# Completion waits for the last resid and x3 stores moved from the end of their own phase into the phase that follows

A Trainium2 kernel in raw Bass, reviewed for correctness before it was run.

## The reference

~~~python
import numpy as np
import jax
import jax.numpy as jnp
def _softmax(x, axis=-1):
    return jax.nn.softmax(x, axis=axis)
def _gelu(x):
    return jax.nn.gelu(x, approximate=True)
def _silu(x):
    return jax.nn.silu(x)
def _sigmoid(x):
    return jax.nn.sigmoid(x)
def _layernorm(x, axis=-1, eps=1e-05):
    m = jnp.mean(x, axis=axis, keepdims=True)
    v = jnp.var(x, axis=axis, keepdims=True)
    return (x - m) / jnp.sqrt(v + eps)
def _scatter_add(tgt, idx, src, axis=0):
    return tgt.at[idx].add(src)
def _segment_sum(src, seg, n):
    return jax.ops.segment_sum(src, seg, n)
kernel_name = 'mk_macaron_d1_jaxref_r8_80d7d2'
def setup_inputs(seed: int=0):
    np.random.seed(seed)
    _w = jnp.asarray
    def _L0_attn_setup():
        import jax, jax.numpy as jnp
        import numpy as np
        DIM = 128
        HEADS = 16
        HEAD_DIM = DIM // HEADS
        B, N = (4, 512)
        key = jax.random.key(seed)
        ks = jax.random.split(key, 9)
        s = 1.0 / np.sqrt(DIM)
        return {'x': jax.random.normal(ks[0], (B, N, DIM), dtype=jnp.float32), 'Wq': jax.random.uniform(ks[1], (DIM, DIM), jnp.float32, -s, s), 'bq': jax.random.uniform(ks[2], (DIM,), jnp.float32, -s, s), 'Wk': jax.random.uniform(ks[3], (DIM, DIM), jnp.float32, -s, s), 'bk': jax.random.uniform(ks[4], (DIM,), jnp.float32, -s, s), 'Wv': jax.random.uniform(ks[5], (DIM, DIM), jnp.float32, -s, s), 'bv': jax.random.uniform(ks[6], (DIM,), jnp.float32, -s, s), 'Wp': jax.random.uniform(ks[7], (DIM, DIM), jnp.float32, -s, s), 'bp': jax.random.uniform(ks[8], (DIM,), jnp.float32, -s, s)}
    _L0_attn_in = _L0_attn_setup()
    def _L0_ffn_setup():
        import jax, jax.numpy as jnp
        import numpy as np
        DIM = 128
        INTER = 176
        N_EXPERTS = 16
        TOPK = 2
        N_SHARED = 2
        SHARED_INTER = N_SHARED * INTER
        ROUTE_SCALE = 1.0
        key = jax.random.key(seed)
        ks = jax.random.split(key, 16)
        s = 0.02
        return {'x': jax.random.normal(ks[0], (2, 256, DIM), dtype=jnp.float32), 'gate_w': jax.random.normal(ks[1], (DIM, N_EXPERTS), dtype=jnp.float32) * s, 'gate_b': jnp.zeros((N_EXPERTS,), dtype=jnp.float32), 'w1': jax.random.normal(ks[2], (N_EXPERTS, DIM, INTER), dtype=jnp.float32) * s, 'b1': jnp.zeros((N_EXPERTS, INTER), dtype=jnp.float32), 'w3': jax.random.normal(ks[3], (N_EXPERTS, DIM, INTER), dtype=jnp.float32) * s, 'b3': jnp.zeros((N_EXPERTS, INTER), dtype=jnp.float32), 'w2': jax.random.normal(ks[4], (N_EXPERTS, INTER, DIM), dtype=jnp.float32) * s, 'b2': jnp.zeros((N_EXPERTS, DIM), dtype=jnp.float32), 'sw1': jax.random.normal(ks[5], (DIM, SHARED_INTER), dtype=jnp.float32) * s, 'sb1': jax.random.normal(ks[6], (SHARED_INTER,), dtype=jnp.float32) * s, 'sw3': jax.random.normal(ks[7], (DIM, SHARED_INTER), dtype=jnp.float32) * s, 'sb3': jax.random.normal(ks[8], (SHARED_INTER,), dtype=jnp.float32) * s, 'sw2': jax.random.normal(ks[9], (SHARED_INTER, DIM), dtype=jnp.float32) * s, 'sb2': jax.random.normal(ks[10], (DIM,), dtype=jnp.float32) * s}
    _L0_ffn_in = _L0_ffn_setup()
    _d = {'L0_attn_x': _L0_attn_in['x'], 'L0_attn_Wq': _L0_attn_in['Wq'], 'L0_attn_bq': _L0_attn_in['bq'], 'L0_attn_Wk': _L0_attn_in['Wk'], 'L0_attn_bk': _L0_attn_in['bk'], 'L0_attn_Wv': _L0_attn_in['Wv'], 'L0_attn_bv': _L0_attn_in['bv'], 'L0_attn_Wp': _L0_attn_in['Wp'], 'L0_attn_bp': _L0_attn_in['bp'], 'L0_ffn_gate_w': _L0_ffn_in['gate_w'], 'L0_ffn_gate_b': _L0_ffn_in['gate_b'], 'L0_ffn_w1': _L0_ffn_in['w1'], 'L0_ffn_b1': _L0_ffn_in['b1'], 'L0_ffn_w3': _L0_ffn_in['w3'], 'L0_ffn_b3': _L0_ffn_in['b3'], 'L0_ffn_w2': _L0_ffn_in['w2'], 'L0_ffn_b2': _L0_ffn_in['b2'], 'L0_ffn_sw1': _L0_ffn_in['sw1'], 'L0_ffn_sb1': _L0_ffn_in['sb1'], 'L0_ffn_sw3': _L0_ffn_in['sw3'], 'L0_ffn_sb3': _L0_ffn_in['sb3'], 'L0_ffn_sw2': _L0_ffn_in['sw2'], 'L0_ffn_sb2': _L0_ffn_in['sb2']}
    _x0 = _d['L0_attn_x']
    _d['L0_attn_x'] = jax.random.normal(jax.random.fold_in(jax.random.key(seed), 1), (8, 1024, 128), dtype=_x0.dtype)
    del _x0
    return _d
def reference(L0_attn_x, L0_attn_Wq, L0_attn_bq, L0_attn_Wk, L0_attn_bk, L0_attn_Wv, L0_attn_bv, L0_attn_Wp, L0_attn_bp, L0_ffn_gate_w, L0_ffn_gate_b, L0_ffn_w1, L0_ffn_b1, L0_ffn_w3, L0_ffn_b3, L0_ffn_w2, L0_ffn_b2, L0_ffn_sw1, L0_ffn_sb1, L0_ffn_sw3, L0_ffn_sb3, L0_ffn_sw2, L0_ffn_sb2):
    def _L0_attn_ref(x, Wq, bq, Wk, bk, Wv, bv, Wp, bp):
        import jax, jax.numpy as jnp
        import numpy as np
        DIM = 128
        HEADS = 16
        HEAD_DIM = DIM // HEADS
        B, N = (4, 512)
        b, n, d = x.shape
        q = x @ Wq + bq
        k = x @ Wk + bk
        v = x @ Wv + bv
        split = lambda t: t.reshape(b, n, HEADS, HEAD_DIM).transpose(0, 2, 1, 3)
        q, k, v = (split(q), split(k), split(v))
        q = jax.nn.elu(q) + 1.0
        k = jax.nn.elu(k) + 1.0
        kv = jnp.einsum('bhnd,bhnf->bhdf', k, v)
        out = jnp.einsum('bhnd,bhdf->bhnf', q, kv)
        out = out.transpose(0, 2, 1, 3).reshape(b, n, d)
        return out @ Wp + bp
    def _L0_ffn_ref(x, gate_w, gate_b, w1, b1, w3, b3, w2, b2, sw1, sb1, sw3, sb3, sw2, sb2):
        import jax, jax.numpy as jnp
        import numpy as np
        DIM = 128
        INTER = 176
        N_EXPERTS = 16
        TOPK = 2
        N_SHARED = 2
        SHARED_INTER = N_SHARED * INTER
        ROUTE_SCALE = 1.0
        shape = x.shape
        xf = x.reshape(-1, DIM)
        logits = xf @ gate_w + gate_b
        scores = jax.nn.softmax(logits.astype(jnp.float32), axis=-1)
        top_vals, top_idx = jax.lax.top_k(scores, TOPK)
        weights = (top_vals * ROUTE_SCALE).astype(x.dtype)
        cw = (jax.nn.one_hot(top_idx, N_EXPERTS, dtype=x.dtype) * weights[..., None]).sum(axis=1)
        h = jnp.einsum('td,edh->teh', xf, w1) + b1
        g = jnp.einsum('td,edh->teh', xf, w3) + b3
        a = jax.nn.silu(h) * g
        y = jnp.einsum('teh,ehd,te->td', a, w2, cw) + cw @ b2
        z = jax.nn.silu(xf @ sw1 + sb1) * (xf @ sw3 + sb3) @ sw2 + sb2
        return (y + z).reshape(shape)
    x = L0_attn_x
    x = x + 0.5 * _L0_ffn_ref(_layernorm(x, axis=-1), L0_ffn_gate_w, L0_ffn_gate_b, L0_ffn_w1, L0_ffn_b1, L0_ffn_w3, L0_ffn_b3, L0_ffn_w2, L0_ffn_b2, L0_ffn_sw1, L0_ffn_sb1, L0_ffn_sw3, L0_ffn_sb3, L0_ffn_sw2, L0_ffn_sb2)
    x = x + _L0_attn_ref(_layernorm(x, axis=-1), L0_attn_Wq, L0_attn_bq, L0_attn_Wk, L0_attn_bk, L0_attn_Wv, L0_attn_bv, L0_attn_Wp, L0_attn_bp)
    x = x + 0.5 * _L0_ffn_ref(_layernorm(x, axis=-1), L0_ffn_gate_w, L0_ffn_gate_b, L0_ffn_w1, L0_ffn_b1, L0_ffn_w3, L0_ffn_b3, L0_ffn_w2, L0_ffn_b2, L0_ffn_sw1, L0_ffn_sb1, L0_ffn_sw3, L0_ffn_sb3, L0_ffn_sw2, L0_ffn_sb2)
    return x
_drawn_inputs = setup_inputs
def setup_inputs(seed=0):
    import zlib
    import numpy as np
    out = dict(_drawn_inputs(seed))
    spreads = {'L0_ffn_gate_b': (0.0, 0.469),
     'L0_ffn_b1': (0.0, 0.8),
     'L0_ffn_b3': (0.0, 0.8),
     'L0_ffn_b2': (0.0, 0.349)}
    factors = {'L0_attn_bq': 4.821,
     'L0_attn_bk': 4.215,
     'L0_attn_bp': 200.0,
     'L0_ffn_gate_w': 8.0,
     'L0_ffn_w1': 8.0,
     'L0_ffn_w3': 8.0,
     'L0_ffn_w2': 8.0,
     'L0_ffn_sw1': 8.0,
     'L0_ffn_sb1': 8.0,
     'L0_ffn_sw3': 8.0,
     'L0_ffn_sb3': 8.0,
     'L0_ffn_sw2': 8.0}
    for name, (base, spread) in spreads.items():
        noise = np.random.default_rng([zlib.crc32(name.encode()), seed]).standard_normal(out[name].shape)
        drawn = base * np.exp(spread * noise) if base else spread * noise
        out[name] = jnp.asarray(drawn.astype(out[name].dtype))
    for name, factor in factors.items():
        out[name] = (out[name] * factor).astype(out[name].dtype)
    return out
~~~

## The kernel before

This version passed the check below.

Parts that the change does not touch are left out, as marked.

~~~python
from contextlib import ExitStack, contextmanager
import concourse.bass as bass
from concourse import mybir
F32 = mybir.dt.float32
F32R = mybir.dt.float32r
BF16 = mybir.dt.bfloat16
I32 = mybir.dt.int32
U32 = mybir.dt.uint32
ACT = mybir.ActivationFunctionType
ALU = mybir.AluOpType
AX = mybir.AxisListType.X
ds = bass.ds
P = 128
D = 128
HEAD_DIM = 8
E = 16
INTER = 176
UP = 2 * INTER
SH = 352
GROUPS = 8
GT = 8
TILES = GROUPS * GT
TOKENS = TILES * P
K_TOP = 2
SLOT_TILES = TOKENS * K_TOP // P + E
PAIRS = SLOT_TILES // 2
ROW = D + 2
CHUNK = 4
CHUNKS = TILES // CHUNK
FEAT = [(0, 128), (128, 128), (256, 96)]
A0 = 96
A1 = INTER - A0
EPS = 1e-5
RING = 8
SENT_EARLY = 3
REGION = TOKENS + P
RTILES = REGION // P
PADS = 2 * E
XS_ROWS = E * REGION + PADS * P
MAGIC = float(3 << 22)
@contextmanager
def phase(nc):
    sems = []
    def sem(name):
        sems.append(nc.alloc_semaphore(name=name))
# ... lines 46 to 49 left out
def wait(eng, sem, value):
    if not (isinstance(value, int) and value <= 0):
        eng.wait_ge(sem, value)
def build(nc, x, wq, bq, wk, bk, wv, bv, wp, bp, gate_w, gate_b, w1, b1, w3, b3, w2, b2,
          sw1, sb1, sw3, sb3, sw2, sb2, out, xs_dram, ys_dram, resid, x3, xhat_t):
    top = ExitStack()
    with top:
        def sb(name, shape, dt=F32, ctx=top):
            return ctx.enter_context(nc.sbuf_tensor(name, shape, dt))
        def ps(name, shape, ctx, dt=F32):
            return ctx.enter_context(nc.psum_tensor(name, shape, dt))
        def sem(name):
            return top.enter_context(nc.semaphore(name))
        class W:
            pass
        k = W()
        k.w13h, k.w13l = sb("w13h", [P, E * UP], F32R), sb("w13l", [P, E * UP], F32R)
        k.w2hl = sb("w2hl", [A0 + 1, 2, E, 2 * D], F32R)
        k.b13 = sb("b13", [33, E * UP], F32R)
        k.sw13h, k.sw13l = sb("sw13h", [P, 2 * SH], F32R), sb("sw13l", [P, 2 * SH], F32R)
        k.sw2hl = sb("sw2hl", [P, 3, 2 * D], F32R)
        k.sb13 = sb("sb13", [P, 2, 3])
        k.wq, k.wkv, k.wp = sb("wq_s", [P, D]), sb("wkv_s", [P, 2 * D]), sb("wp_s", [P, D])
        k.bkvp = sb("bkvp", [33, 6 * D], F32R)
        k.bq = sb("bq_s", [P, 1])
        k.gw, k.gb = sb("gw_s", [P, E]), sb("gb_s", [P, E])
        k.ident = sb("ident", [P, P])
        k.onesr = sb("onesr", [33, P], F32R)
        k.tri, k.onesb = sb("tri", [P, P], BF16), sb("onesb", [P, P], BF16)
        k.blockdiag = sb("blockdiag", [P, P])
        k.iota_e, k.ones_e = sb("iota_e", [P, E]), sb("ones_e", [P, E])
        k.iota_j = sb("iota_j", [P, 2])
        k.region = sb("region", [P, E])
        k.nhalf = sb("nhalf", [P, GT])
        k.tile_expert = sb("tile_expert", [1, SLOT_TILES], I32)
        k.tile_at = sb("tile_at", [1, SLOT_TILES], I32)
        k.pad_at = sb("pad_at", [1, E], I32)
        k.zero, k.pad_tail = sb("zero", [P, D]), sb("pad_tail", [P, PADS, 2])
        k.first_in = [sem("first_in0"), sem("first_in1")]
        k.gate_in, k.smalls_in, k.padded = sem("gate_in"), sem("smalls_in"), sem("padded")
        x_v = x.rearrange("b (p i) d -> p b i d", i=GT)
        out_v = out.rearrange("b (p i) d -> p b i d", i=GT)
        resid_v = resid.rearrange("b (p i) d -> p b i d", i=GT)
        x3_v = x3.rearrange("b (p i) d -> p b i d", i=GT)
        xt_v = xhat_t.rearrange("b p n -> p b n")
        ys_v = ys_dram.rearrange("(r c) d -> r (c d)", c=K_TOP)[0:TOKENS, :]
        ys_v = ys_v.rearrange("(b p i) d -> p b i d", i=GT, p=P)
        for n, src in enumerate((x_v, x3_v)):
            with ExitStack() as ctx:
                xrow = sb(f"xrow{n}", [P, TILES, ROW], ctx=ctx)
                r_ = W()
                r_.onehot = [sb(f"onehot{n}{q}", [P, TILES, E], BF16, ctx) for q in range(K_TOP)]
                r_.mask = sb(f"mask{n}", [P, TILES, E], BF16, ctx)
                r_.rec, r_.second = (sb(f"{m}{n}", [P, TILES], ctx=ctx)
                                     for m in ("rec", "second"))
                r_.slot = [sb(f"slot{n}{q}", [P, TILES], I32, ctx) for q in range(K_TOP)]
                r_.base = [sb(f"base{n}{q}", [P, E], ctx=ctx) for q in range(2)]
                with ExitStack() as staging:
                    if n == 0:
                        stage_weights(k, sb, staging, bk, bv, bp, sw1, sw3, sw2, sb2)
                        setup(nc, k, xs_dram, src, xrow, wq, bq, wk, wv, wp, gate_w, gate_b,
                              sb1, sb3)
                    norm_and_gate(nc, k, sb, ps, n, src, xrow, r_, xs_dram, xt_v,
                                  (w1, b1, w3, b3, w2, b2) if n == 0 else None)
                share(nc, k, sb, ps, n, src, xrow, r_, xs_dram, xt_v, resid_v)
            if n == 0:
                experts(nc, k, sb, ps, n, xs_dram, ys_dram)
                attention(nc, k, sb, ps, resid_v, ys_v, x3_v)
        rs = sb("rs", [P, GROUPS, GT, D])
        experts(nc, k, sb, ps, 1, xs_dram, ys_dram, (rs, resid_v))
        combine(nc, k, sb, rs, ys_v, out_v)
def load_group(eng, src, xrow, g, done):
    eng.dma_start(xrow[:, ds(g * GT, GT), 0:D],
                  src[:, ds(g, 1)].rearrange("p b i d -> p (b i) d")).then_inc(done, 16)
def stage_weights(k, sb, ctx, bk, bv, bp, sw1, sw3, sw2, sb2):
    raws13 = sb("raws13", [P, 2 * SH], ctx=ctx)
# ... lines 126 to 206 left out
def norm_and_gate(nc, k, sb, ps, n, src, xrow, r_, xs, xt_v, weights):
    with phase(nc) as sem, ExitStack() as ctx:
# ... lines 209 to 224 left out
        if weights:
# ... lines 226 to 228 left out
            rawb = [sb(f"rawb{r}", [33, 2, UP], ctx=ctx) for r in range(2)]
        in_ready = k.first_in if n == 0 else [sem(f"a{n}_in{r}") for r in range(2)]
        kept = [sem(f"a{n}_kept{r}") for r in range(2)]
        xt_kept = [sem(f"a{n}_xtkept{r}") for r in range(2)]
# ... lines 233 to 249 left out
        def turn(s, g, r):
            return 16 * (s // 2 + 1) if isinstance(g, int) else 8 * (g - r) + 16
        def wslices(r, g):
            es = ds(2 * g, 2)
# ... lines 254 to 259 left out
        with nc.Block() as block:
            @block.sync
            def _(sp):
# ... lines 263 to 281 left out
                def step(s, g):
# ... lines 283 to 289 left out
                    elif s < 8:
# ... lines 291 to 294 left out
                        sp.dma_start(xt_v[:, ds(g, 1)].rearrange("p b n -> p (b n)"),
                                     xt[s % 2][:]).then_inc(xt_kept[s % 2], 16)
                        if weights and 1 <= s < 7:
                            load_weights(s + 1, g + 1)
                steps(sp, step)
                for r in range(2):
                    sp.wait_ge(kept[r], 16 * GROUPS // 2)
                    sp.wait_ge(xt_kept[r], 16 * GROUPS // 2)
            @block.vector
            def _(dve):
# ... lines 305 to 310 left out
                def step(s, g):
# ... lines 312 to 314 left out
                    if front:
                        dve.wait_ge(in_ready[r], turn(s + 1, g if isinstance(g, int) else g + 1,
                                                      r))
                        dve.sem_inc(passed, 1)
# ... lines 319 to 395 left out
                    if top2:
# ... lines 397 to 402 left out
                        last.then_inc(onehots, 1)
                    if weights and top2:
                        dve.wait_ge(whi, g)
                        b = k.b13[32:33, ds((g - 1) * 2 * UP, 2 * UP)]
                        dve.tensor_tensor(b, rawb[(s - 1) % 2][32:33].rearrange(
                            "p e n -> p (e n)"), b.bitcast(F32), ALU.subtract).then_inc(blo, 1)
                    if top2:
# ... lines 410 to 413 left out
                        dve.reduce_sum(ssum[:], ex[:], AX).then_inc(summed, 1)
                    if weights and s == 9:
                        for m, (raw, h, l) in enumerate(k.halves):
                            dve.wait_ge(shi, m + 1)
# ... lines 418 to 423 left out
            def _(pool):
                pool.iota(xrow[:, :, D:D + 1].bitcast(I32).rearrange("p (b i) a -> p b (i a)",
                                                                     i=GT),
                          pattern=[[2 * GT * P, GROUPS], [2, GT]], base=0,
                          channel_multiplier=2 * GT).then_inc(payload, 1)
                pool.wait_ge(payload, 1)
                for g in range(-1, 10):
                    if g < 7:
                        pool.wait_ge(var, g + 2)
                        wait(pool, xh_ready, g)
                        pool.tensor_tensor(rs[(g + 1) % 2][:], ve[:], k.nhalf[:], ALU.pow
                                           ).then_inc(rstd, 1)
                    if weights and 1 <= g < 9:
                        pool.wait_ge(whi, g)
                        for raw, h, l in wslices((g - 1) % 2, g - 1):
                            last = pool.tensor_tensor(l, raw, h.bitcast(F32), ALU.subtract)
                        last.then_inc(wlo, 1)
                    if 2 <= g < 9:
                        pool.wait_ge(slots, g - 1)
                        pool.wait_ge(weighted, g - 1)
                        pool.wait_ge(kept[g % 2], 16 * (g // 2))
                        for q in range((g - 2) * GT, (g - 2) * GT + SENT_EARLY):
                            pool.indirect_dma_start(
                                xs, bass.IndirectOffsetOnAxis(r_.slot[0][:, q:q + 1], 0),
                                xrow[:, q, :], None).then_inc(sent, 16)
                pool.wait_ge(sent, 16 * SENT_EARLY * (GROUPS - 1))
            @block.scalar
            def _(act):
                if n == 1:
                    for g in range(2):
                        load_group(act, src, xrow, g, in_ready[g])
                def step(s, g):
                    if 0 <= s < 6:
                        load_group(act, src, xrow, g + 2, in_ready[s % 2])
                    if 0 <= s < 8:
                        act.wait_ge(xpose, g + 1)
                        wait(act, gate, g - 1)
                        if s >= 2:
                            act.wait_ge(xt_kept[s % 2], turn(s, g, s % 2) - 16)
                        act.activation(xt[s % 2][:], pt[s % 2][:], ACT.Copy).then_inc(xt_ready, 1)
                    if 1 <= s < 9:
                        act.wait_ge(dev_ready, g)
                        wait(act, summed, g - 1)
                        act.activation(ex[:], dev[:], ACT.Exp).then_inc(ex_ready, 1)
                    if s < 7:
                        r = (s + 1) % 2
                        act.wait_ge(nmr, g + 2)
                        wait(act, xpose, g)
                        if s >= 1:
                            act.wait_ge(kept[r], turn(s + 1, g if isinstance(g, int) else g + 1,
                                                      r) - 16)
                        act.sem_inc(passed, 1)
                        xg = xrow[:, ds((g + 1) * GT, GT), 0:D]
                        for t in range(GT):
                            last = act.activation(xh[r][:, t], xg[:, t], ACT.Identity,
                                                  bias=nm[r][:, t:t + 1], scale=rs[r][:, t:t + 1])
                        last.then_inc(xh_ready, 1)
                    if weights and 0 <= s < 8:
                        r = s % 2
                        act.wait_ge(w_in[r], 9 * turn(s, g, r))
                        act.sem_inc(passed, 1)
                        for raw, h, _l in wslices(r, g):
                            act.activation(h, raw, ACT.Copy)
                        act.activation(k.b13[:, ds(2 * g * UP, 2 * UP)],
                                       rawb[r][:].rearrange("p e n -> p (e n)"), ACT.Copy
                                       ).then_inc(whi, 1)
                    if weights and s == 9:
                        act.wait_ge(staged, 16 * len(k.staged))
                        for raw, h, _l in k.halves:
# ... lines 493 to 530 left out
def share(nc, k, sb, ps, n, src, xrow, r_, xs, xt_v, resid):
    with phase(nc) as sem, ExitStack() as ctx:
# ... lines 533 to 539 left out
        rx = [t(f"rx{r}", [P, CHUNK, D]) for r in range(2)]
        ro = [t(f"ro{r}", [P, CHUNK, D]) for r in range(2)]
        xth = [t(f"xth{r}", [P, 512], F32R) for r in range(2)]
        xtl = [t(f"xtl{r}", [P, 512], F32R) for r in range(2)]
# ... lines 544 to 557 left out
        rx_ready = [sem(f"s{n}_rx{r}") for r in range(2)]
        stored = [sem(f"s{n}_st{r}") for r in range(2)]
        def steps(eng, step, first=-1, after=1):
            for c in range(first, 4):
                step(c, c)
            with eng.Fori(0, 5) as i:
                step(4, 2 * i + 4)
                step(5, 2 * i + 5)
            for c in range(14, CHUNKS + after):
                step(c, c)
        def turn(c, cv, r):
            return 16 * (c // 2 + 1) if isinstance(cv, int) else 8 * (cv - r) + 16
        def chunk_of(ap, c, cv):
            b = cv // 2 if isinstance(cv, int) else None
            h = c % 2
            if b is None:
                b = (cv - h) // 2
            return ap[:, ds(b, 1), h * CHUNK:(h + 1) * CHUNK].rearrange("p b i d -> p (b i) d")
        with nc.Block() as block:
            @block.sync
            def _(sp):
                def load_x(c, cv):
                    h = c % 2
                    b = (cv - h) // 2
                    part = xt_v[:, ds(b, 1), h * 512:(h + 1) * 512].rearrange("p b n -> p (b n)")
                    wait(sp, lo, cv - 1)
                    sp.dma_start(xt_in[h][:], part).then_inc(in_ready[h], 16)
                def step(c, cv):
                    r = c % 2
                    if c < CHUNKS - 1:
                        load_x(c + 1, cv + 1)
                    wait(sp, outr, cv - 1)
                    sp.sem_inc(passed, 1)
                    if c < CHUNKS:
                        sp.dma_start(rx[r][:], chunk_of(src, c, cv)).then_inc(rx_ready[r], 16)
                    if c >= 2:
                        sp.dma_start(chunk_of(resid, c, cv - 2), ro[r][:]
                                     ).then_inc(stored[r], 16)
                load_x(0, 0)
                for c in (0, 1):
                    step(c, c)
                sp.wait_ge(k.padded, 32)
                sp.wait_ge(tab_done, 1)
                _, at_ = nc.values_load_multi_w_load_instructions(
                    k.pad_at[0:1, :], engines=[mybir.EngineType.SP], min_val=0,
                    max_val=(E - 1) * REGION + TOKENS,
                    skip_runtime_bounds_check_because="a region's start plus at most its tokens")
                for e in range(E):
                    pad = E * REGION + (E + e) * P
                    sp.dma_start(xs[ds(at_[e], P), :], xs[pad:pad + P, :]).then_inc(padded, 16)
                for c in (2, 3):
                    step(c, c)
                with sp.Fori(0, 5) as i:
                    step(4, 2 * i + 4)
                    step(5, 2 * i + 5)
                for c in range(14, CHUNKS + 2):
                    step(c, c)
                sp.wait_ge(padded, 16 * E)
                for r in range(2):
                    sp.wait_ge(stored[r], 16 * CHUNKS // 2)
            @block.gpsimd
            def _(pool):
                for g in range(GROUPS):
                    early = SENT_EARLY if g < GROUPS - 1 else 0
                    for q in range(g * GT + early, (g + 1) * GT):
                        pool.indirect_dma_start(xs,
                                                bass.IndirectOffsetOnAxis(
                                                    r_.slot[0][:, q:q + 1], 0),
                                                xrow[:, q, :], None).then_inc(sent0, 16)
                pool.wait_ge(sent0, 16 * (TILES - SENT_EARLY * (GROUPS - 1)))
                pool.iota(xrow[:, :, D:D + 1].bitcast(I32).rearrange("p (b i) a -> p b (i a)",
                                                                     i=GT),
                          pattern=[[2 * GT * P, GROUPS], [2, GT]], base=1,
                          channel_multiplier=2 * GT).then_inc(payload, 1)
                pool.wait_ge(w_ready, 1)
                pool.tensor_copy(xrow[:, :, D + 1:D + 2], wsec[:].unsqueeze(2)
                                 ).then_inc(payload, 1)
                pool.wait_ge(payload, 2)
                for q in range(TILES):
                    pool.indirect_dma_start(xs,
                                            bass.IndirectOffsetOnAxis(r_.slot[1][:, q:q + 1], 0),
                                            xrow[:, q, :], None).then_inc(sent1, 16)
                pool.wait_ge(sent1, 16 * TILES)
            @block.vector
            def _(dve):
                links = [0]
                def link(ins):
                    links[0] += 1
                    ins.then_inc(chain, 1)
# ... lines 647 to 651 left out
                dve.memset(al[96:97, 2].bitcast(F32), 0.0)
                full = r_.base[GROUPS % 2]
                dve.tensor_copy(k.pad_at[:], full[0:1, :])
                link(dve.tensor_tensor(need[:], full[:], k.region[:], ALU.subtract))
# ... lines 656 to 674 left out
                def step(c, cv):
                    for f in range(3):
                        m, mv = 3 * c + f, 3 * cv + f
                        if 0 <= c < CHUNKS:
                            w = FEAT[f][1]
                            dve.wait_ge(silu, mv + 1)
                            dve.wait_ge(up, mv + 1)
                            wait(dve, alo, mv - 1)
                            dve.scalar_tensor_tensor(
                                act_f[m % 2][0:w], p_hg[(2 * m + 1) % 4][0:w], k.sb13[0:w, 1, f:f + 1],
                                sil[m % 2][0:w], ALU.add, ALU.mult).then_inc(aa, 1)
                        if 1 <= m <= 3 * CHUNKS:
                            g, w = (f - 1) % 3, FEAT[(f - 1) % 3][1]
                            dve.wait_ge(ahi, mv)
                            dve.tensor_tensor(al[0:w, g], act_f[(m - 1) % 2][0:w],
                                              ah[0:w, g].bitcast(F32), ALU.subtract
                                              ).then_inc(alo, 1)
                        if f == 1 and c < CHUNKS - 1:
                            r = (c + 1) % 2
                            dve.wait_ge(hi, cv + 2)
                            dve.tensor_tensor(xtl[r][:], xt_in[r][:], xth[r][:].bitcast(F32),
                                              ALU.subtract).then_inc(lo, 1)
                        if f == 2 and 1 <= c <= CHUNKS:
                            r = (c - 1) % 2
                            z = p_z[r][:].rearrange("p a (i n) -> p (a i) n", n=2 * D)
                            dve.wait_ge(down, 3 * cv)
                            dve.wait_ge(rx_ready[r], turn(c - 1, cv if isinstance(cv, int)
                                                          else cv - 1, r))
                            dve.scalar_tensor_tensor(rx[r][:], z[:, :, 0:D], 0.5, rx[r][:],
                                                     ALU.mult, ALU.add).then_inc(outh, 1)
                        if f == 0 and c >= 2:
                            r = c % 2
                            z = p_z[r][:].rearrange("p a (i n) -> p (a i) n", n=2 * D)
                            dve.wait_ge(outh, cv - 1)
                            if c >= 4:
                                dve.wait_ge(stored[r], turn(c - 2, cv if isinstance(cv, int)
                                                            else cv - 2, r) - 16)
                            dve.scalar_tensor_tensor(ro[r][:], z[:, :, D:2 * D], 0.5, rx[r][:],
                                                     ALU.mult, ALU.add).then_inc(outr, 1)
                steps(dve, step, after=2)
            @block.scalar
            def _(act):
                act.activation(wtop[:], r_.second[:], ACT.Exp).then_inc(exp2, 1)
                def step(c, cv):
                    for f in range(3):
                        m, mv = 3 * c + f, 3 * cv + f
                        if 0 <= c < CHUNKS:
                            w = FEAT[f][1]
                            act.wait_ge(up_h, mv + 1)
                            wait(act, aa, mv - 1)
                            act.activation(sil[m % 2][0:w], p_hg[2 * m % 4][0:w], ACT.Silu,
                                           bias=k.sb13[0:w, 0, f:f + 1]).then_inc(silu, 1)
                        if 1 <= m <= 3 * CHUNKS:
                            g, w = (f - 1) % 3, FEAT[(f - 1) % 3][1]
                            act.wait_ge(aa, mv)
                            wait(act, down, mv - 3)
                            act.activation(ah[0:w, g], act_f[(m - 1) % 2][0:w], ACT.Copy
                                           ).then_inc(ahi, 1)
                        if f == 1 and c < CHUNKS - 1:
                            r = (c + 1) % 2
                            act.wait_ge(in_ready[r], turn(c + 1, cv if isinstance(cv, int)
                                                          else cv + 1, r))
                            wait(act, up, 3 * cv)
                            act.activation(xth[r][:], xt_in[r][:], ACT.Copy).then_inc(hi, 1)
                steps(act, step)
            @block.tensor
            def _(pe):
                def step(c, cv):
                    for f in range(3):
                        m, mv = 3 * c + f, 3 * cv + f
                        if 0 <= c < CHUNKS:
                            r = c % 2
                            o, w = FEAT[f]
                            if f == 0:
                                pe.wait_ge(lo, cv + 1)
                            for g in range(2):
# ... lines 751 to 756 left out
                                last.then_inc((up_h, up)[g], 1)
                        if 2 <= m <= 3 * CHUNKS + 1:
                            g = (f - 2) % 3
                            w = 97 if g == 2 else P
                            pe.wait_ge(alo, mv - 1)
                            if g == 0:
                                wait(pe, outr, cv - 1)
                            for q in range(CHUNK):
                                tok = slice(q * P, (q + 1) * P)
                                z, o = p_z[(m - 2) // 3 % 2][:, q // 2], (q % 2) * 2 * D
                                pe.matmul(z[:, o:o + 2 * D], ah[0:w, g, tok], k.sw2hl[0:w, g],
                                          start=g == 0 and q % 2 == 0, stop=False,
                                          skip_group_check=True)
                                last = pe.matmul(z[:, o:o + D], al[0:w, g, tok],
# ... lines 771 to 781 left out
def experts(nc, k, sb, ps, n, xs, ys, beside=None):
    with phase(nc) as sem, ExitStack() as ctx:
# ... lines 784 to 799 left out
        brought = sem(f"e{n}_brought")
        x_in = [sem(f"e{n}_in{r}") for r in range(RING)]
        sent = [sem(f"e{n}_sent{r}") for r in range(RING)]
        rows = xs.rearrange("(j p) c -> p j c", p=P)
        LOOPED = (PAIRS - RING) // RING
        def steps(eng, step, last):
            for j in range(-1, 3):
                step(j, j)
            with eng.Fori(0, LOOPED) as i:
                for u in range(RING):
                    step(3 + u, RING * i + (3 + u))
            for j in range(3 + RING * LOOPED, last):
                step(j, j)
        with nc.Block() as block:
            @block.sync
            def _(sp):
                def load(first, free):
                    _, at = nc.values_load_multi_w_load_instructions(
                        k.tile_at[0:1, ds(first, 2 * RING)], engines=[mybir.EngineType.SP],
                        min_val=0, max_val=E * RTILES + E - 1,
                        skip_runtime_bounds_check_because="a tile of a region, or of the first "
                        "padding tiles: fewer than 16 tiles are left over")
                    for r in range(RING):
                        if free is not None:
                            sp.wait_ge(sent[r], free)
                        for t in range(2):
                            sp.dma_start(xin[r][:, t], rows[:, ds(at[2 * r + t], 1)].rearrange(
                                "p j c -> p (j c)")).then_inc(x_in[r], 16)
                load(0, None)
                if beside:
                    sp.dma_start(beside[0][:], beside[1]).then_inc(brought, 16)
                with sp.Fori(1, PAIRS // RING) as i:
                    load(2 * RING * i, 32 * i)
                if beside:
                    sp.wait_ge(brought, 16)
            @block.gpsimd
            def _(pool):
                with pool.Fori(0, PAIRS // RING) as i:
                    for r in range(RING):
                        pool.wait_ge(yy, RING * i + (r + 1))
                        pool.sem_inc(passed, 1)
                        for t in range(2):
                            pool.indirect_dma_start(
                                ys, bass.IndirectOffsetOnAxis(
                                    xin[r][:, t, D:D + 1].bitcast(I32), 0),
                                y[r][:, t, :], None).then_inc(sent[r], 16)
                for r in range(RING):
                    pool.wait_ge(sent[r], 32 * (PAIRS // RING))
            @block.vector
            def _(dve):
                for r in range(2):
                    dve.memset(ah[r][A0:A0 + 1].bitcast(F32), 1.0)
                    dve.memset(al[r][A0:A0 + 1].bitcast(F32), 0.0)
                def step(j, jv):
                    if j < PAIRS - 1:
                        r = (j + 1) % 2
                        dve.wait_ge(xhi, jv + 2)
                        dve.tensor_tensor(xtl[r][:], p_x[:, 0:2 * P], xth[r][:].bitcast(F32),
                                          ALU.subtract).then_inc(xlo, 1)
# ... lines 859 to 907 left out
            def _(pe):
# ... lines 909 to 917 left out
                def step(j, jv):
                    if j < PAIRS - 1:
                        s = (j + 1) % RING
                        turns = (32 * ((j + 1) // RING + 1) if isinstance(jv, int)
                                 else 32 * ((jv + (1 - s)) // RING + 1))
                        pe.wait_ge(x_in[s], turns)
                        wait(pe, xlo, jv + 1)
# ... lines 925 to 978 left out
def attention(nc, k, sb, ps, resid, ys, x3):
    with phase(nc) as sem, ExitStack() as ctx:
# ... lines 981 to 992 left out
        p_t, p_q = ps("t_pt", [P, 2, 512], ctx), ps("t_pq", [P, 2, 512], ctx)
        p_kv = ps("t_pkv", [P, 2, 512], ctx)
        p_b, p_c = ps("t_pb", [P, 512], ctx), ps("t_pc", [P, 512], ctx)
        in_ready = [sem(f"t_in{r}") for r in range(2)]
        names = ("ysum", "x2r", "stats", "aggr", "var", "rstds", "nmr", "xhr", "xpose", "xtr",
                 "qmm", "mqr", "rqr", "eqr", "phqr", "kvmm", "mkr", "ekr", "phkr", "vtk", "kvtr",
                 "kvpmm", "kvpr", "omm", "x3r", "passed", "stored")
        s = {m: sem(f"t_{m}") for m in names}
        def steps(eng, step):
            for g in (-2, -1, 0, 1):
                step(g, g)
            with eng.Fori(0, 2) as i:
                step(2, 2 * i + 2)
                step(3, 2 * i + 3)
            for g in (6, 7, 8):
                step(g, g)
        def group(ap, gv):
            return ap[:, ds(gv, 1)].rearrange("p b i d -> p (b i) d")
        def tiles(gv):
            return xa[:, ds(gv * GT, GT)]
        k_of = p_kv[:].rearrange("p a (t n) -> p (a t) n", n=2 * D)[:, :, 0:D]
        v_of = p_kv[:].rearrange("p a (t n) -> p (a t) n", n=2 * D)[:, :, D:2 * D]
        q_of = p_q[:].rearrange("p a n -> p (a n)")
        with nc.Block() as block:
            @block.sync
            def _(sp):
                def load(g, gv):
                    sp.dma_start(tiles(gv), group(resid, gv)).then_inc(in_ready[g % 2], 16)
                    sp.dma_start(yt[g % 2][:], group(ys, gv)).then_inc(in_ready[g % 2], 16)
                def store(gv):
                    sp.wait_ge(s["x3r"], gv + 1)
                    sp.dma_start(group(x3, gv), tiles(gv)).then_inc(s["stored"], 16)
                def step(g, gv):
                    if g < 6:
                        wait(sp, s["x2r"], gv + 1)
                        load(g + 2, gv + 2)
                    if g >= 2:
                        store(gv - 2)
                steps(sp, step)
                store(GROUPS - 1)
                sp.wait_ge(s["stored"], 16 * GROUPS)
            @block.gpsimd
            def _(pool):
                def step(g, gv):
                    r = g % 2
                    if g < 6:
                        turns = 32 * ((g + 2) // 2 + 1) if isinstance(gv, int) else (
                            16 * (gv + 2 - r) + 32)
                        pool.wait_ge(in_ready[r], turns)
                        pool.tensor_tensor(yt[r][:, :, 0:D], yt[r][:, :, 0:D],
                                           yt[r][:, :, D:2 * D], ALU.add).then_inc(s["ysum"], 1)
                    if g < 6:
                        pool.wait_ge(s["var"], gv + 3)
                        wait(pool, s["xhr"], gv + 1)
                        pool.tensor_tensor(rs[r][:], ve[:], k.nhalf[:], ALU.pow
                                           ).then_inc(s["rstds"], 1)
                steps(pool, step)
            @block.vector
            def _(dve):
                def step(g, gv):
                    r = g % 2
                    if 0 <= g < 8:
                        dve.wait_ge(s["kvmm"], 2 * gv + 1)
                        dve.tensor_scalar(ek[:], k_of, 0.0, None, ALU.min).then_inc(s["mkr"], 1)
                    if g < 6:
                        x2 = tiles(gv + 2)
                        dve.wait_ge(s["ysum"], gv + 3)
                        dve.tensor_tensor(x2, x2, yt[r][:, :, 0:D], ALU.add
                                          ).then_inc(s["x2r"], 1)
                    if g >= 1:
# ... lines 1063 to 1102 left out
                    if g >= 1:
                        dve.wait_ge(s["omm"], gv)
                        x3_ = tiles(gv - 1)
                        dve.tensor_tensor(x3_, p_q[:].rearrange("p a (t n) -> p (a t) n", n=D),
                                          x3_, ALU.add).then_inc(s["x3r"], 1)
# ... lines 1108 to 1113 left out
            def _(act):
                def step(g, gv):
# ... lines 1116 to 1139 left out
                    if g < 6:
                        act.wait_ge(s["nmr"], gv + 3)
                        wait(act, s["xpose"], gv + 2)
                        x2 = tiles(gv + 2)
                        for q in range(GT):
                            last = act.activation(xh[:, q], x2[:, q], ACT.Identity,
# ... lines 1146 to 1210 left out
def combine(nc, k, sb, rs, ys, out):
    with phase(nc) as sem, ExitStack() as ctx:
        yt = [sb(f"c_yt{r}", [P, GT, 2 * D], ctx=ctx) for r in range(4)]
        in_ready = [sem(f"c_in{r}") for r in range(GROUPS)]
        half, ysum, stored = sem("c_half"), sem("c_ysum"), sem("c_stored")
        with nc.Block() as block:
            @block.sync
            def _(sp):
                for g in range(GROUPS):
                    if g >= 4:
                        sp.wait_ge(ysum, g - 3)
                    sp.dma_start(yt[g % 4][:], ys[:, g]).then_inc(in_ready[g], 16)
                sp.wait_ge(stored, 16 * GROUPS)
            @block.vector
            def _(dve):
                for g in range(GROUPS):
                    dve.wait_ge(in_ready[g], 16)
                    dve.tensor_tensor(rs[:, g], rs[:, g], yt[g % 4][:, :, 0:D], ALU.add
# ... lines 1229 to 1233 left out
            def _(act):
                for g in range(GROUPS):
                    act.wait_ge(ysum, g + 1)
                    act.dma_start(out[:, g], rs[:, g]).then_inc(stored, 16)
INS = ["attn_x", "attn_Wq", "attn_bq", "attn_Wk", "attn_bk", "attn_Wv", "attn_bv", "attn_Wp",
       "attn_bp", "ffn_gate_w", "ffn_gate_b", "ffn_w1", "ffn_b1", "ffn_w3", "ffn_b3", "ffn_w2",
       "ffn_b2", "ffn_sw1", "ffn_sb1", "ffn_sw3", "ffn_sb3", "ffn_sw2", "ffn_sb2"]
def kernel(**inputs):
# ... lines 1242 to 1246 left out
    for name in INS:
        a = np.ascontiguousarray(inputs["L0_" + name])
        arrays["in_" + name] = a
        args.append(nc.dram_tensor("in_" + name, a.shape, mybir.dt.from_np(a.dtype),
                                   kind="ExternalInput").ap())
    shape = [GROUPS, GT * P, D]
    args.append(nc.dram_tensor("out", shape, F32, kind="ExternalOutput").ap())
    xs = nc.dram_tensor("xs", [XS_ROWS, ROW], F32).ap()
    ys = nc.dram_tensor("ys", [TOKENS * K_TOP + PADS * P, D], F32).ap()
    resid = nc.dram_tensor("resid", shape, F32).ap()
    x3 = nc.dram_tensor("x3", shape, F32).ap()
    xhat_t = nc.dram_tensor("xhat_t", [GROUPS, P, GT * P], F32).ap()
    build(nc, *args, xs, ys, resid, x3, xhat_t)
    r = run_bass_kernel_spmd(nc, [arrays], core_ids=[0])
    return r.results[0]["out"]
~~~

## The change

The change hides the latency of the last DRAM stores at two phase boundaries. The last two `resid` stores of `share` and the last `x3` store of `attention` now increment kernel-long semaphores, `k.resid_last[n]` and `k.x3_last`, so each phase can close without waiting for them. The next phase waits just before it could need the data: `experts` before it fetches `resid`, and the second `norm_and_gate` before it loads group 2 of `x3`.

~~~diff
--- before.py
+++ after.py
@@ -85,8 +85,9 @@
         k.tile_at = sb("tile_at", [1, SLOT_TILES], I32)
         k.pad_at = sb("pad_at", [1, E], I32)
         k.zero, k.pad_tail = sb("zero", [P, D]), sb("pad_tail", [P, PADS, 2])
         k.first_in = [sem("first_in0"), sem("first_in1")]
+        k.x3_last, k.resid_last = sem("x3_last"), [sem("resid_last0"), sem("resid_last1")]
         k.gate_in, k.smalls_in, k.padded = sem("gate_in"), sem("smalls_in"), sem("padded")
         x_v = x.rearrange("b (p i) d -> p b i d", i=GT)
         out_v = out.rearrange("b (p i) d -> p b i d", i=GT)
         resid_v = resid.rearrange("b (p i) d -> p b i d", i=GT)
@@ -452,8 +453,10 @@
                 if n == 1:
                     for g in range(2):
                         load_group(act, src, xrow, g, in_ready[g])
                 def step(s, g):
+                    if n == 1 and s == 0:
+                        act.wait_ge(k.x3_last, 16)
                     if 0 <= s < 6:
                         load_group(act, src, xrow, g + 2, in_ready[s % 2])
                     if 0 <= s < 8:
                         act.wait_ge(xpose, g + 1)
@@ -590,10 +593,10 @@
                     sp.sem_inc(passed, 1)
                     if c < CHUNKS:
                         sp.dma_start(rx[r][:], chunk_of(src, c, cv)).then_inc(rx_ready[r], 16)
                     if c >= 2:
-                        sp.dma_start(chunk_of(resid, c, cv - 2), ro[r][:]
-                                     ).then_inc(stored[r], 16)
+                        sp.dma_start(chunk_of(resid, c, cv - 2), ro[r][:]).then_inc(
+                            stored[r] if c < CHUNKS else k.resid_last[n], 16)
                 load_x(0, 0)
                 for c in (0, 1):
                     step(c, c)
                 sp.wait_ge(k.padded, 32)
@@ -613,9 +616,9 @@
                 for c in range(14, CHUNKS + 2):
                     step(c, c)
                 sp.wait_ge(padded, 16 * E)
                 for r in range(2):
-                    sp.wait_ge(stored[r], 16 * CHUNKS // 2)
+                    sp.wait_ge(stored[r], 16 * (CHUNKS // 2 - 1))
             @block.gpsimd
             def _(pool):
                 for g in range(GROUPS):
                     early = SENT_EARLY if g < GROUPS - 1 else 0
@@ -825,8 +828,9 @@
                         for t in range(2):
                             sp.dma_start(xin[r][:, t], rows[:, ds(at[2 * r + t], 1)].rearrange(
                                 "p j c -> p (j c)")).then_inc(x_in[r], 16)
                 load(0, None)
+                sp.wait_ge(k.resid_last[n], 32)
                 if beside:
                     sp.dma_start(beside[0][:], beside[1]).then_inc(brought, 16)
                 with sp.Fori(1, PAIRS // RING) as i:
                     load(2 * RING * i, 32 * i)
@@ -1018,20 +1022,20 @@
             def _(sp):
                 def load(g, gv):
                     sp.dma_start(tiles(gv), group(resid, gv)).then_inc(in_ready[g % 2], 16)
                     sp.dma_start(yt[g % 2][:], group(ys, gv)).then_inc(in_ready[g % 2], 16)
-                def store(gv):
+                def store(gv, done):
                     sp.wait_ge(s["x3r"], gv + 1)
-                    sp.dma_start(group(x3, gv), tiles(gv)).then_inc(s["stored"], 16)
+                    sp.dma_start(group(x3, gv), tiles(gv)).then_inc(done, 16)
                 def step(g, gv):
                     if g < 6:
                         wait(sp, s["x2r"], gv + 1)
                         load(g + 2, gv + 2)
                     if g >= 2:
-                        store(gv - 2)
+                        store(gv - 2, s["stored"])
                 steps(sp, step)
-                store(GROUPS - 1)
-                sp.wait_ge(s["stored"], 16 * GROUPS)
+                store(GROUPS - 1, k.x3_last)
+                sp.wait_ge(s["stored"], 16 * (GROUPS - 1))
             @block.gpsimd
             def _(pool):
                 def step(g, gv):
                     r = g % 2
~~~

## The check

The check is the build for the chip, then a run in the instruction-level simulator with its race detector on. The run must end, and the outputs must be finite and agree with the reference within bounds. The ways it can end:

A. it passes
B. a data race: two accesses to the same memory (SBUF, PSUM or DRAM) that nothing orders, a PSUM bank conflict among them
C. a semaphore race: a wait that different increments can meet, or an increment or clear that is not ordered with a wait and can change what the wait sees
D. deadlock or hang: instructions wait on each other for ever, whether the build finds the cycle, the simulator stops, or the run times out
E. NaN or inf turns up in an output or on the way
F. wrong values: finite, but they differ from the reference by more than the check allows
G. a read of memory that was never written or still holds another tile's data, or an access out of bounds
H. the build refuses the kernel: no space, an operand or instruction that the hardware rules do not allow, or a check of the builder such as low-precision accumulation
I. the chip stops the program with an error

## The review, before the run

**Counts.** `CHUNKS` is 16. Steps c = 2..15 put seven stores on each `stored[r]`, which gives 112 and matches `16 * (CHUNKS // 2 - 1)`. Steps 16 and 17 put 32 on `k.resid_last[n]`, and the wait asks for 32. The vector engine's last waits at c = 16 and 17 ask for `turn(c - 2, ...) - 16` = 112, which the stores of c = 14 and 15 reach. The steps inside `Fori` have c = 4 and 5, so they choose `stored`. In `attention`, groups 0..6 give 112 on `s["stored"]` and group 7 gives 16 on `k.x3_last`. No wait is short and no cycle appears.

**Semaphore life.** The three new semaphores belong to `top`, so a phase's cleanup does not touch them. Each is waited for at its full total. The Trainium skill's page "DMA: Bandwidth & Descriptors" says only the full count shows that all data landed. Safe.

**DRAM order.** The early loads in the second `norm_and_gate` read `x3` groups 0 and 1, which `s["stored"]` covers. Group 7 is loaded at g = 5, after `act.wait_ge(k.x3_last, 16)` on the same engine. The later reads of `x3` in `share` follow the phase boundary. `beside` is fetched after `sp.wait_ge(k.resid_last[n], 32)`, and attention's reads of `resid` come after that phase. Safe.

**SBUF sources of the deferred stores.** A store also reads its source until it completes. `xa` and `ro` are scoped to their phase, and their bytes are handed out again when it closes. The old waits protected them; the new waits cover only the engine that needs the DRAM data. By contrast, `k.zero` and `k.pad_tail`, used by transfers that cross phases, live in `top`.

*attention to norm_and_gate, n = 1.* The store of `tiles(GROUPS - 1)` reads tiles 56..63 of `xa`, bytes 28672..32767 of that tensor. `xrow1` is the first allocation after attention's buffers are released. If `xa` is attention's first buffer, both start at the same base. At the start of the phase Pool runs `pool.iota(xrow[:, :, D:D + 1]...)`, which writes 4 bytes at 520·t + 512 for every tile t. For t = 55..62 that is 29112..32755, inside the source still being read. Pool waits for nothing tied to `k.x3_last`; only ScalarE does, at s = 0. A phase barrier orders engines but not an SP DMA whose semaphore nobody has awaited. The result is an unordered DMA read against a Pool write. If `xa` starts later, group 7 may fall on norm buffers instead, and ScalarE already writes one `xh` buffer at s = -1, before its wait.

*share to experts.* `xrow` and the routing tensors take 40576 bytes, so `ro` lies above that, after at least `rx` (4096). With n = 0, experts starts at the base and may stay below `ro`. With n = 1, `rs` takes 32768 bytes first; `xin` (8320) and `y` (8192) alone reach 49280, and `xth`, `xtl`, `ah` and `al` come on top. The range very likely covers `ro`. `load(0, None)` is issued before the wait, and vector, scalar and tensor work never waits for `k.resid_last`. The vector memsets of `ah` and `al` wait for nothing. That same skill page says two DMAs through one engine are not ordered.

**Other checks.** Shapes, dtypes, PSUM use and arithmetic are unchanged, and three more semaphores are a small addition to the pool.

**Least trusted place.** The reuse of `xa`'s last group under Pool's iota in `xrow1`, then `ro` under the second experts phase. The exact layout rests on omitted allocation lines, which is the main chance of a pass.

Chances: A 17%, B 76%, C 2%, D 1%, E 0.5%, F 2%, G 1%, H 0.3%, I 0.2%.

Forecast: B

## The result

The version read memory that it had not written, or went out of bounds.

~~~text
RuntimeError: Attempt to read data for sbuf tensor t_xa (id: 130) accessed memory that's potentially conflicting with
  - xrow1 (line 58, 
~~~

## The repair

A later version passed the same check. Against the failing version:

~~~diff
--- before.py
+++ after.py
@@ -80,19 +80,19 @@
         k.iota_e, k.ones_e = sb("iota_e", [P, E]), sb("ones_e", [P, E])
         k.iota_j = sb("iota_j", [P, 2])
         k.region = sb("region", [P, E])
         k.nhalf = sb("nhalf", [P, GT])
         k.tile_expert = sb("tile_expert", [1, SLOT_TILES], I32)
         k.tile_at = sb("tile_at", [1, SLOT_TILES], I32)
         k.pad_at = sb("pad_at", [1, E], I32)
         k.zero, k.pad_tail = sb("zero", [P, D]), sb("pad_tail", [P, PADS, 2])
         k.first_in = [sem("first_in0"), sem("first_in1")]
-        k.x3_last, k.resid_last = sem("x3_last"), [sem("resid_last0"), sem("resid_last1")]
+        k.resid_last = [sem("resid_last0"), sem("resid_last1")]
         k.gate_in, k.smalls_in, k.padded = sem("gate_in"), sem("smalls_in"), sem("padded")
         x_v = x.rearrange("b (p i) d -> p b i d", i=GT)
         out_v = out.rearrange("b (p i) d -> p b i d", i=GT)
         resid_v = resid.rearrange("b (p i) d -> p b i d", i=GT)
         x3_v = x3.rearrange("b (p i) d -> p b i d", i=GT)
         xt_v = xhat_t.rearrange("b p n -> p b n")
         ys_v = ys_dram.rearrange("(r c) d -> r (c d)", c=K_TOP)[0:TOKENS, :]
         ys_v = ys_v.rearrange("(b p i) d -> p b i d", i=GT, p=P)
         for n, src in enumerate((x_v, x3_v)):
@@ -448,20 +448,18 @@
                                 xs, bass.IndirectOffsetOnAxis(r_.slot[0][:, q:q + 1], 0),
                                 xrow[:, q, :], None).then_inc(sent, 16)
                 pool.wait_ge(sent, 16 * SENT_EARLY * (GROUPS - 1))
             @block.scalar
             def _(act):
                 if n == 1:
                     for g in range(2):
                         load_group(act, src, xrow, g, in_ready[g])
                 def step(s, g):
-                    if n == 1 and s == 0:
-                        act.wait_ge(k.x3_last, 16)
                     if 0 <= s < 6:
                         load_group(act, src, xrow, g + 2, in_ready[s % 2])
                     if 0 <= s < 8:
                         act.wait_ge(xpose, g + 1)
                         wait(act, gate, g - 1)
                         if s >= 2:
                             act.wait_ge(xt_kept[s % 2], turn(s, g, s % 2) - 16)
                         act.activation(xt[s % 2][:], pt[s % 2][:], ACT.Copy).then_inc(xt_ready, 1)
                     if 1 <= s < 9:
@@ -1017,30 +1015,30 @@
         k_of = p_kv[:].rearrange("p a (t n) -> p (a t) n", n=2 * D)[:, :, 0:D]
         v_of = p_kv[:].rearrange("p a (t n) -> p (a t) n", n=2 * D)[:, :, D:2 * D]
         q_of = p_q[:].rearrange("p a n -> p (a n)")
         with nc.Block() as block:
             @block.sync
             def _(sp):
                 def load(g, gv):
                     sp.dma_start(tiles(gv), group(resid, gv)).then_inc(in_ready[g % 2], 16)
                     sp.dma_start(yt[g % 2][:], group(ys, gv)).then_inc(in_ready[g % 2], 16)
-                def store(gv, done):
+                def store(gv):
                     sp.wait_ge(s["x3r"], gv + 1)
-                    sp.dma_start(group(x3, gv), tiles(gv)).then_inc(done, 16)
+                    sp.dma_start(group(x3, gv), tiles(gv)).then_inc(s["stored"], 16)
                 def step(g, gv):
                     if g < 6:
                         wait(sp, s["x2r"], gv + 1)
                         load(g + 2, gv + 2)
                     if g >= 2:
-                        store(gv - 2, s["stored"])
+                        store(gv - 2)
                 steps(sp, step)
-                store(GROUPS - 1, k.x3_last)
-                sp.wait_ge(s["stored"], 16 * (GROUPS - 1))
+                store(GROUPS - 1)
+                sp.wait_ge(s["stored"], 16 * GROUPS)
             @block.gpsimd
             def _(pool):
                 def step(g, gv):
                     r = g % 2
                     if g < 6:
                         turns = 32 * ((g + 2) // 2 + 1) if isinstance(gv, int) else (
                             16 * (gv + 2 - r) + 32)
                         pool.wait_ge(in_ready[r], turns)
                         pool.tensor_tensor(yt[r][:, :, 0:D], yt[r][:, :, 0:D],
~~~

## Which parts matter

Each of these was run through the same check:

- only the part of the repair at lines 457 to 458 (from `if n == 1 and s == 0:`) of the failing version: read memory that it had not written, or went out of bounds, as before
- the repair without its part at lines 89 to 89 (from `k.x3_last, k.resid_last = sem("x3_last"), [sem("resid_last0"), sem("re`) of the failing version: passed the check

## Why

**The fault.** In the failing version `attention` ends with `store(GROUPS - 1, k.x3_last)` and then `sp.wait_ge(s["stored"], 16 * (GROUPS - 1))`. The wait covers the stores of groups 0 to 6, which give 7 × 16 = 112. The store of group 7 increments only `k.x3_last`, and nothing in the printed lines of `attention` waits for that semaphore.

That store has two ends. Its destination is `x3` in DRAM, and the new wait in `norm_and_gate`, `act.wait_ge(k.x3_last, 16)`, protects the reader of that destination. Its source is `tiles(gv)`, which is `xa[:, ds(gv * GT, GT)]`, tiles 56 to 63 of the attention phase's `xa`. The deferred wait leaves this source unprotected.

**How the message comes about.** After `attention` returns, the loop over `n` goes to its second trip and enters `xrow = sb(f"xrow{n}", [P, TILES, ROW], ctx=ctx)`. The tool names `t_xa` as the tensor being read and `xrow1` as the conflicting one. So `xrow1` had been given bytes of `t_xa` while the last `x3` store still had to read them. By counting lines from the known line 89, line 58 of the file is `return ctx.enter_context(nc.sbuf_tensor(name, shape, dt))`, the allocation inside `sb`. The message therefore points to where `xrow1` got its memory, and names no writing instruction in the part shown.

The ScalarE wait cannot help. It sits at s = 0 of the next phase, after `xrow1` has taken the bytes. It also holds back only ScalarE, while Pool's first `iota` into `xrow` has no wait before it.

**What the repair does.** It returns group 7 to `s["stored"]` and restores `sp.wait_ge(s["stored"], 16 * GROUPS)`. SP now reaches the end of its block only after all eight stores have reported completion. `xa` is then given up only when no store still reads it. This cures the fault for `xa`; it does not merely quiet the check.

**What the runs decide.** Removing only the two lines `if n == 1 and s == 0:` and `act.wait_ge(k.x3_last, 16)` fails as before, so that wait was not the cause. The repair without its edit at line 89 passes, so allocating or not allocating `k.x3_last` has no bearing. What remains is the edits in `attention`. The ScalarE wait has to go with them, because `k.x3_last` would no longer be incremented and the wait could never be met (not run). A smaller repair would keep the change and add `sp.wait_ge(k.x3_last, 16)` at the end of SP's block in `attention` (not run).

**What stays open.** The repaired version keeps the same deferral for the last two `resid` stores of `share`, whose sources are the phase's `ro` buffers, and it passes. The runs do not tell whether `ro` is clear of the next phase's tensors. The start address of `xa` and the rest of the body of `phase` are in omitted lines. The cut message does not show which access to `xrow1` was involved.

## On a chip

It could do harm: if Pool writes bytes of `xrow1` that the store has still to read as its source, `x3` receives wrong bytes and the output is wrong with no error. This rests on the code, which does not put Pool's first `iota` into `xrow1` behind `k.x3_last`, and on the Trainium skill's page "DMA: Bandwidth & Descriptors", by which only the full semaphore count shows that a transfer is done. No chip run is shown, and a store that had read its source early would do no damage.

## The review in hindsight

The review named the cause: the store of `tiles(GROUPS - 1)` still reads `xa` while `xrow1` takes over its bytes. It chose another letter. The step that went wrong is "The result is an unordered DMA read against a Pool write", with 1% left for G. It assumed that the race detector would report first. The review itself had said that these bytes "are handed out again when it closes". Once a write to `xrow1` has reached those bytes, a read through `xa` is a read of memory that holds another tensor's data, which the simulator can refuse with a report of its own. The letter should have followed the released tensor.

The step that decided the location was sound: "A store also reads its source until it completes", followed by comparing the lifetime of `xa` with the point where `k.x3_last` is awaited.

The second suspicion, "The range very likely covers `ro`", is not settled by the runs. The repaired version keeps that deferral and passes the check.

## What to carry to other kernels

When a completion wait of a store is moved later, check both ends of the transfer: the readers of the destination, and the life of the source buffer. The bytes of a source allocated for one phase must not be written through another tensor until the store is known to have read them, even if every reader of the destination waits correctly. A read through a tensor whose bytes have been allocated again and written through the new tensor can be refused as a read of foreign memory, so do not assume that such a fault shows up as a data race. A neighbouring deferral of the same form that passes is not thereby shown to be ordered.
